# A change to a kernel

A Trainium2 kernel in raw Bass. Each change is traced through the code before it is run; then its result is given, and at the end why.

## The inputs

The reference program's inputs, by name, type and shape:

~~~text
x: float32 [16, 256, 512]
ctx_512: float32 [16, 256, 256]
fside_BxSxS_0: float32 [16, 256, 256]
L0_xattn_a_ln1_g: float32 [512]
L0_xattn_a_ln1_b: float32 [512]
L0_xattn_a_ln2_g: float32 [256]
L0_xattn_a_ln2_b: float32 [256]
L0_xattn_a_Wq: float32 [512, 512]
L0_xattn_a_bq: float32 [512]
L0_xattn_a_Wk: float32 [256, 512]
L0_xattn_a_bk: float32 [512]
L0_xattn_a_Wv: float32 [256, 512]
L0_xattn_a_bv: float32 [512]
L0_xattn_a_Wo: float32 [512, 512]
L0_xattn_a_bo: float32 [512]
L0_xattn_v_ln1_g: float32 [512]
L0_xattn_v_ln1_b: float32 [512]
L0_xattn_v_ln2_g: float32 [256]
L0_xattn_v_ln2_b: float32 [256]
L0_xattn_v_Wq: float32 [512, 512]
L0_xattn_v_bq: float32 [512]
L0_xattn_v_Wk: float32 [256, 512]
L0_xattn_v_bk: float32 [512]
L0_xattn_v_Wv: float32 [256, 512]
L0_xattn_v_bv: float32 [512]
L0_xattn_v_Wo: float32 [512, 512]
L0_xattn_v_bo: float32 [512]
L0_xattn_ln_g: float32 [512]
L0_xattn_ln_b: float32 [512]
L0_xattn_fc_W: float32 [512, 512]
L0_xattn_fc_b: float32 [512]
~~~

## The kernel

This version passes the check below. Parts that the changes do not touch are left out, as marked.

~~~python
from contextlib import ExitStack
import concourse.bass as bass
from concourse import mybir
F32 = mybir.dt.float32
F32R = mybir.dt.float32r
ALU = mybir.AluOpType
ACT = mybir.ActivationFunctionType
AX_X = mybir.AxisListType.X
P = 128
EPS = 1e-5
MODS = ("a", "v")
VECTORS = [((m, n), f"L0_xattn_{MODS[m]}_{n}") for m in (0, 1) for n in ("ln1_g", "ln2_g", "bq", "bk", "bv")]
VECTORS += [(n, f"L0_xattn_{n}") for n in ("ln_g", "ln_b")]
NORM_ROWS = ("ln1_b", "ln1_g", "ln2_b", "ln2_g")
def build(nc, a):
    B, S, D = a["x"].shape
    D2 = a["ctx_512"].shape[2]
    E = a["L0_xattn_a_Wq"].shape[1]
    DC, EC, D2C = D // P, E // P, D2 // P
    T = S // P
    TILES = 2 * T
    PAIRS = B // 2
    ROWS = TILES * P
    SCALE = float(E) ** -0.5
# ... lines 25 to 29 left out
    def par(m, name):
        return a[f"L0_xattn_{MODS[m]}_{name}"]
    ctx = ExitStack()
    with ctx:
        def sb(name, shape, dt=F32, stack=ctx):
            return stack.enter_context(nc.sbuf_tensor(name, shape, dt))
        def sem(name):
            return ctx.enter_context(nc.semaphore(name))
        prod = [ctx.enter_context(nc.psum_tensor(f"prod{k}", [P, 512], F32)) for k in range(4)]
        turn = [ctx.enter_context(nc.psum_tensor(f"turn{k}", [P, 512], F32)) for k in range(4)]
# ... lines 40 to 45 left out
        c_row = sb("c_row", [P, D])
        f_row = sb("f_row", [P, D])
        ident = sb("ident", [P, P])
        ones = sb("ones", [P, P])
        vec = sb("vec", [P, 48])
# ... lines 51 to 84 left out
        WqT = [sb(f"WqT{m}", [P, EC, D], stack=first) for m in (0, 1)]
        M_scaled = sb("M_scaled", [P, 2, DC, D2], stack=first)
        bk_rep = sb("bk_rep", [P, 2, EC, P], stack=first)
        vec_rows = sb("vec_rows", [64, P], stack=first)
        norm_rows = sb("norm_rows", [P, 2, 2 * D + 2 * D2], stack=first)
        WkT_b2 = sb("WkT_b2", [P, 2, EC, D2], stack=first)
# ... lines 91 to 101 left out
        bo_v = sb("bo_v", [P, D], stack=second)
        b2_rows = sb("b2_rows", [P, 2, D2], stack=second)
        scratch = sb("scratch", [P, D2], stack=second)
        Wo = [sb(f"Wo{m}", [P, EC, D], stack=second) for m in (0, 1)]
        second.close()
        WvT = [x_res[:, 2 * m:2 * m + 2, :].rearrange("p n d -> p (n d)").rearrange("p (c e) -> p c e", c=EC)
               for m in (0, 1)]
        fcW = y
        WqT_b1 = probs[:].rearrange("p b m t s -> p (b m t s)").rearrange("p (c e) -> p c e", c=EC)
# ... lines 111 to 118 left out
        def vec_cols(key):
            at, c = vec_at[key]
            return vec[:, at:at + c]
        def col(kind, m, k0=0, k1=4):
            at = (kind * 2 + m) * 4
            return cols[:, at + k0:at + k1]
        def r0_col(m):
            return cols[:, 32 + m:33 + m]
        G1S, BQ, BK, BV = range(4)
        C_STEPS, F_STEPS = 2 + 2 * EC, 1 + DC
        b1_row, g1_row = [[norm_rows[:, m, k * D:(k + 1) * D] for m in (0, 1)] for k in (0, 1)]
        b2_row, g2_row = [[norm_rows[:, m, 2 * D + k * D2:2 * D + (k + 1) * D2] for m in (0, 1)] for k in (0, 1)]
        ld = {k: sem(k + "_loaded") for k in ("vec", "WqT0", "WqT1", "WkT0", "WkT1", "WvT0", "WvT1", "Wo0", "Wo1", "b2_rows",
                                              "fcW", "norm_rows0", "norm_rows1", "rows")}
        zeroed = sem("zeroed")
        ident_ready = sem("ident_ready")
        ones_ready = sem("ones_ready")
# ... lines 136 to 138 left out
        products = sem("products")
        sums = sem("sums")
        bias_cols = sem("bias_cols")
        bk_rep_ready = sem("bk_rep_ready")
        r0_sums = sem("r0_sums")
        dots = sem("dots")
        bv_ready = sem("bv_ready")
        row_sums = sem("row_sums")
# ... lines 147 to 157 left out
        rows_full = sem("rows_full")
        rows_ready = sem("rows_ready")
        fc_hi_done = sem("fc_hi_done")
        fc_lo_done = sem("fc_lo_done")
# ... lines 162 to 178 left out
        zc_full, zc_hi, zc_lo = sem("zc_full"), sem("zc_hi"), sem("zc_lo")
# ... lines 180 to 190 left out
        exp_done = sem("exp_done")
# ... lines 192 to 194 left out
        res_ready = sem("res_ready")
        y_ready = sem("y_ready")
# ... lines 197 to 204 left out
        def wait(eng, s, pair, per, n):
            v = pair * per + n
            if not isinstance(v, int) or v > 0:
                eng.wait_ge(s, v)
        def passes(hi_l, lo_l, hi_r, lo_r):
            return ((hi_l, hi_r), (hi_l, lo_r), (lo_l, hi_r))
        def steps(program):
            def run(eng):
                program(-1, False, True, True)
                program(0, True, True, True)
                with eng.Fori(1, PAIRS - 2) as i:
                    program(i, True, True, True)
                program(PAIRS - 2, True, True, False)
                program(PAIRS - 1, True, False, False)
            return run
        block = ctx.enter_context(nc.Block())
        @block.sync
        def _(sp):
            def load_x(p):
                for b in (0, 1):
                    sp.dma_start(x_in[:, b * T:(b + 1) * T, :].rearrange("p t d -> p (t d)"),
                                 x_rows[p, :, b, :]).then_inc(x_loaded, 16)
            def load_ctx(p, m):
                sp.dma_start(z2[:, m, :, :].rearrange("p (b t) d -> p b (t d)", b=2),
                             ctx_rows[m][p, :, :, :]).then_inc(ctx_loaded[m], 16)
            def load_res(p):
                for b in (0, 1):
                    sp.dma_start(x_res[:, b * T:(b + 1) * T, :].rearrange("p t d -> p (t d)"),
                                 x_rows[p, :, b, :]).then_inc(res_loaded, 16)
            def weight(dst, src, s):
                sp.dma_start(dst[:], src.rearrange("(c p) n -> p c n", p=P)).then_inc(s, 16)
            def row(dst, src, s):
                sp.dma_start(dst, src[None, :].to_broadcast([P, src.shape[0]])).then_inc(s, 16)
            sp.dma_start(vec_rows[0:NVEC, :], a["vectors"]).then_inc(ld["vec"], 16)
            for m in (0, 1):
                weight(WkT[m], a[f"WkT{m}"], ld[f"WkT{m}"])
                weight(WqT[m], a[f"WqT{m}"], ld[f"WqT{m}"])
                row(norm_rows[:, m, :], a["norm_rows"][m, :], ld[f"norm_rows{m}"])
                if m == 0:
                    load_x(0)
            for m in (0, 1):
                load_ctx(0, m)
            for m in (0, 1):
                weight(WvT[m], a[f"WvT{m}"], ld[f"WvT{m}"])
            for m in (0, 1):
                row(b2_rows[:, m, :], par(m, "ln2_b"), ld["b2_rows"])
            for m in (0, 1):
                weight(Wo[m], par(m, "Wo"), ld[f"Wo{m}"])
            row(c_row[:], par(0, "bo"), ld["rows"])
            row(bo_v[:], par(1, "bo"), ld["rows"])
            row(f_row[:], a["L0_xattn_fc_b"], ld["rows"])
            weight(fcW, a["L0_xattn_fc_W"], ld["fcW"])
            wait(sp, z1_ready, 0, 4, 4)
            load_x(1)
            def body(i, back, front, norms):
                X, Y, Z = i, i + 1, i + 2
                if norms:
                    wait(sp, zc_full, Y, 4, 4)
                    wait(sp, z2r_lo_done, Y, 2, 2)
                    for m in (0, 1):
                        load_ctx(Z, m)
                    if not isinstance(i, int) or i + 3 < PAIRS:
                        wait(sp, z1_ready, Z, 4, 4)
                        load_x(i + 3)
                if not back:
                    sp.wait_ge(WA_full, 4)
                    load_res(0)
                if back:
                    if front:
                        wait(sp, y_ready, X, 4, 4)
                        load_res(Y)
                    for b in (0, 1):
                        wait(sp, out_ready, X, 4, (b + 1) * T)
                        sp.dma_start(out_rows[X, :, b, :],
                                     y[:, b * T:(b + 1) * T, :].rearrange("p t d -> p (t d)")).then_inc(stored[b], 16)
# ... lines 280 to 289 left out
        def _(pe):
            def mm(out, l, r, start, stop):
                return nc.tensor.matmul(out, l, r, start=start, stop=stop)
# ... lines 293 to 307 left out
            for m in (0, 1):
                pe.wait_ge(bk_rep_ready, m + 1)
                for e in range(EC):
                    last = mm(turn[2 + m][:], bk_rep[:, m, e, :], WqT[m][:, e, :], e == 0, e == EC - 1)
                last.then_inc(w_full, 1)
            pe.wait_ge(M_lo_done, 2 * DC)
            pe.wait_ge(w_ready, 2)
            def key_terms():
                pe.wait_ge(ones_ready, 1)
                for m in (0, 1):
                    pe.wait_ge(bias_cols, 2 * m + 2)
                    for j in range(D2C):
                        for e in range(EC):
                            mm(prod[m][:, j:j + 1], WkT[m][:, e, j * P:(j + 1) * P], col(BQ, m, e, e + 1),
                               e == 0, e == EC - 1)
                    pe.wait_ge(r0_sums, m + 1)
                    mm(prod[m][:, 2:3], ones[:], r0_col(m), True, True).then_inc(u_full, 1)
            def output_weights():
                for m in (0, 1):
                    pe.wait_ge(ld[f"WvT{m}"], 16)
                    pe.wait_ge(ld[f"Wo{m}"], 16)
                    for j in range(D2C):
                        k = m * D2C + j
                        wait(pe, zc_lo, 0, 4, k + 1)
                        for e in range(EC):
                            last = mm(turn[k][:], WvT[m][:, e, j * P:(j + 1) * P], Wo[m][:, e, :], e == 0, e == EC - 1)
                        last.then_inc(WA_full, 1)
                wait(pe, exp_done, 0, 8, 2)
                pe.wait_ge(row_sums, C_STEPS)
                mm(prod[0][:], ones[:], c_row[:], True, True).then_inc(rows_full, 1)
            def linear_row():
                wait(pe, zc_lo, 1, 4, 4)
                pe.wait_ge(row_sums, C_STEPS + F_STEPS)
                mm(turn[3][:], ones[:], f_row[:], True, True).then_inc(rows_full, 1)
            def body(i, back, front, norms):
                X, Y = i, i + 1
                def turn_z1(k):
                    if k == 0:
                        wait(pe, z1_ready, Y, 4, 4)
                    wait(pe, pt_lo, X, 4, k + 1)
                    for n in range(TILES):
                        last = nc.tensor.transpose(turn[k][:, n * P:(n + 1) * P], z1[:, n, k * P:(k + 1) * P], ident[:])
                    last.then_inc(zx_full, 1)
                def context(k):
                    b, m = divmod(k, 2)
                    wait(pe, pt_lo, X, 4, k + 1)
                    wait(pe, out_ready, X - 1, 4, k + 1)
                    if isinstance(i, int) and (i, k) == (0, 0):
                        pe.wait_ge(rows_ready, 1)
                    if b == 0:
                        wait(pe, z2r_lo_done, X, 2, m + 1)
                    for j in range(D2C):
# ... lines 360 to 379 left out
                def turn_z2(k):
                    m, j = divmod(k, D2C)
                    wait(pe, z2_ready, Y, 8, 4 * m + 4)
                    wait(pe, zx_lo, Y, 4, k + 1)
                    for n in range(TILES):
                        last = nc.tensor.transpose(turn[k][:, n * P:(n + 1) * P], z2[:, m, n, j * P:(j + 1) * P], ident[:])
                    last.then_inc(zc_full, 1)
                def output(n):
                    b, t = divmod(n, T)
                    if t == 0:
                        wait(pe, c_lo, X, 4, 2 * b + 2)
                    if front:
                        wait(pe, t_lo, Y, 4, n + 1)
                    for m in (0, 1):
                        for j in range(D2C):
                            l = (cT_hi[:, b, m, j, t * P:(t + 1) * P], cT_lo[:, b, m, j, t * P:(t + 1) * P])
                            for q, (ll, rr) in enumerate(passes(*l, WA_hi[:, m, j, :], WA_lo[:, m, j, :])):
                                last = mm(prod[n][:], ll, rr, (m, j, q) == (0, 0, 0), (m, j, q) == (1, D2C - 1, 2))
                    last.then_inc(f_full, 1)
                def scores(k):
                    b, m = divmod(k, 2)
                    if k < 2:
                        wait(pe, t_lo, Y, 4, 2 * m + 2)
                        wait(pe, zc_lo, Y, 4, 2 * m + 2)
                    if back:
                        wait(pe, y_ready, X, 4, k + 1)
                    for t in range(T):
                        n = b * T + t
                        for j in range(D2C):
                            l = (tT_hi[:, m, j, n * P:(n + 1) * P], tT_lo[:, m, j, n * P:(n + 1) * P])
                            r = (z2T_hi[:, m, j, b * S:(b + 1) * S], z2T_lo[:, m, j, b * S:(b + 1) * S])
                            for q, (ll, rr) in enumerate(passes(*l, *r)):
                                last = mm(prod[k][:, t * S:(t + 1) * S], ll, rr, j == 0 and q == 0,
                                          j == D2C - 1 and q == 2)
                    last.then_inc(s_full, 1)
                def turn_y(n):
                    wait(pe, yn_ready, X, 4, n + 1)
                    if front:
                        wait(pe, zc_lo, Y, 4, n + 1)
                    if isinstance(i, int) and (i, n) == (0, 3):
                        pe.wait_ge(rows_ready, 2)
                    for c in range(DC):
                        last = nc.tensor.transpose(turn[n][:, c * P:(c + 1) * P], yn[:, n % 2, c * P:(c + 1) * P], ident[:])
                    last.then_inc(yt_full, 1)
                def linear(n):
                    wait(pe, yt_lo, X, 4, n + 1)
                    if front:
                        wait(pe, exp_done, Y, 8, 2 * n + 2)
                    for c in range(DC):
                        l = (share_hi[:, n, c * P:(c + 1) * P], share_lo[:, n, c * P:(c + 1) * P])
                        for q, (ll, rr) in enumerate(passes(*l, fc_hi[:, c, :], fc_lo[:, c, :])):
                            last = mm(prod[n][:], ll, rr, c == 0 and q == 0, c == DC - 1 and q == 2)
                    last.then_inc(h_full, 1)
# ... lines 433 to 457 left out
                        output(n)
                        if n >= 2:
                            turn_y(n - 2)
                if isinstance(i, int) and i == 0:
                    linear_row()
                for k in range(4):
                    if front:
                        scores(k)
# ... lines 466 to 480 left out
        def _(act):
            def hi(out, in_, **kw):
                return nc.scalar.activation(out, in_, ACT.Identity if "bias" in kw else ACT.Copy, **kw)
            def hi_M(m, j):
                act.wait_ge(M_scaled_done, m * DC + j + 1)
                hi(M_hi[:, m, j, :], M_scaled[:, m, j, :]).then_inc(M_hi_done, 1)
            for m in (0, 1):
                for kind, at in ((BK, 0), (BQ, 1)):
                    act.wait_ge(products, 2 * m + at + 1)
                    for e in range(EC):
                        slot = WkT_b2[:, m, e, :] if kind == BK else WqT_b1[:, e, :]
                        nc.scalar.activation(slot, slot, ACT.Copy, accum_out=col(kind, m, e, e + 1)).then_inc(sums, 1)
                    for j in (2 * at, 2 * at + 1):
                        hi_M(m, j)
                    if kind == BK:
                        act.wait_ge(ones_ready, 1)
                        act.wait_ge(bias_cols, 2 * m + 1)
                        for e in range(EC):
                            last = hi(bk_rep[:, m, e, :], ones[:], scale=col(BK, m, e, e + 1))
                        last.then_inc(bk_rep_ready, 1)
            def output_constants():
                act.wait_ge(ld["fcW"], 16)
                for c in range(DC):
                    hi(fc_hi[:, c, :], fcW[:, c, :], scale=vec_cols("ln_g")[:, c:c + 1]).then_inc(fc_hi_done, 1)
                for m in (0, 1):
                    for j in range(D2C):
                        k = m * D2C + j
                        act.wait_ge(WA_full, k + 1)
                        hi(WA_hi[:, m, j, :], turn[k][:], scale=vec_cols((m, "ln2_g"))[:, j:j + 1]).then_inc(WA_hi_done, 1)
            def body(i, back, front, norms):
                X, Y = i, i + 1
                def sum_product(k):
                    n, m = divmod(k, 2)
                    slot = probs[:, k % 4 // 2, k % 2, :, :].rearrange("p t s -> p (t s)")
                    wait(act, r_product, Y, 8, k + 1)
                    nc.scalar.activation(slot, slot, ACT.Copy, accum_out=r_sum[:, n, m:m + 1]).then_inc(r_summed, 1)
                def hi_y(n):
                    wait(act, yt_full, X, 4, n + 1)
                    hi(share_hi[:, n, :], turn[n][:]).then_inc(yt_hi, 1)
                def exp(k):
                    b, m = divmod(k, 2)
                    wait(act, bias_ready, Y, 4, k + 1)
                    for t in range(T):
                        nc.scalar.activation(probs[:, b, m, t, :], prod[k][:, t * S:(t + 1) * S], ACT.Exp,
                                             bias=exp_bias[:, b, m, t:t + 1],
                                             accum_out=exp_sum[:, b, m, t:t + 1]).then_inc(exp_done, 1)
                def normalise(k):
                    b, m = divmod(k, 2)
                    wait(act, inv_ready, Y, 4, k + 1)
                    for t in range(T):
                        nc.scalar.activation(probs[:, b, m, t, :], probs[:, b, m, t, :], ACT.Copy,
                                             scale=exp_inv[:, b, m, t:t + 1]).then_inc(probs_ready, 1)
# ... lines 533 to 543 left out
                if front:
                    for k in range(4):
                        m, j = divmod(k, D2C)
                        if j == 0:
                            wait(act, z2_ready, Y, 8, 4 * m + 4)
                            hi(z2r_hi[:, m, :, :].rearrange("p n d -> p (n d)"),
                               z2[:, m, :, :].rearrange("p n d -> p (n d)")).then_inc(z2r_hi_done, 1)
                        wait(act, t_full, Y, 4, k + 1)
                        hi(tT_hi[:, m, j, :], prod[k][:], bias=u_col[:, m, j:j + 1]).then_inc(t_hi, 1)
                        wait(act, zc_full, Y, 4, k + 1)
                        hi(z2T_hi[:, m, j, :], turn[k][:]).then_inc(zc_hi, 1)
                        sum_product(k + 4)
                if back:
                    for n in range(3):
                        hi_y(n)
                if front:
                    exp(0)
                if back:
                    hi_y(3)
                if front:
# ... lines 564 to 568 left out
                    normalise(2)
                    normalise(3)
                    if not back:
                        output_constants()
                    for k in range(4):
                        wait(act, pt_full, Y, 4, k + 1)
                        hi(share_hi[:, k, :], turn[k][:]).then_inc(pt_hi, 1)
            steps(body)(act)
        @block.vector
        def _(dve):
            def lo(out, in_, h):
                return nc.vector.tensor_tensor(out, in_, h.bitcast(F32), ALU.subtract)
            def lo_scaled(out, in_, s, h):
                return nc.vector.scalar_tensor_tensor(out, in_, s, h.bitcast(F32), ALU.mult, ALU.subtract)
            def x_bn_stats(p):
                wait(dve, x_loaded, p, 32, 32)
                for n in range(TILES):
                    nc.vector.bn_stats(x_bn[:, n, :], x_in[:, n, :]).then_inc(x_bn_done, 1)
            def x_bn_wait(p):
                wait(dve, x_bn_done, p, 4, 4)
            def x_bn_aggr():
                for n in range(TILES):
                    nc.vector.bn_aggr(x_mv[:, n, :], x_bn[:, n, :]).then_inc(x_stats, 1)
            def norm_x(p, n):
                wait(dve, x_rstd_done, p, 1, 1)
                nc.vector.tensor_scalar(z1[:, n, :], x_in[:, n, :], x_mv[:, n, 0:1], x_rstd[:, n:n + 1],
                                        ALU.subtract, ALU.mult).then_inc(z1_ready, 1)
            def ctx_bn_stats(p, m):
                wait(dve, ctx_loaded[m], p, 16, 16)
                for n in range(TILES):
                    nc.vector.bn_stats(ctx_bn[:, m, n, :], z2[:, m, n, :]).then_inc(ctx_bn_done, 1)
            def ctx_bn_wait(p, m):
                wait(dve, ctx_bn_done, p, 8, 4 * m + 4)
            def ctx_bn_aggr(m):
                for n in range(TILES):
                    nc.vector.bn_aggr(ctx_mv[:, m, n, :], ctx_bn[:, m, n, :]).then_inc(ctx_stats, 1)
            def norm_ctx(p, m):
                wait(dve, ctx_rstd_done, p, 2, m + 1)
                for n in range(TILES):
                    nc.vector.tensor_scalar(z2[:, m, n, :], z2[:, m, n, :], ctx_mv[:, m, n, 0:1],
                                            ctx_rstd[:, m, n:n + 1], ALU.subtract, ALU.mult).then_inc(z2_ready, 1)
# ... lines 610 to 616 left out
            def lo_M(k):
                m, j = divmod(k, DC)
                dve.wait_ge(M_hi_done, k + 1)
                lo(M_lo[:, m, j, :], M_scaled[:, m, j, :], M_hi[:, m, j, :]).then_inc(M_lo_done, 1)
# ... lines 621 to 634 left out
            for k in range(DC, 2 * DC):
                lo_M(k)
            for m in (0, 1):
                dve.wait_ge(w_full, m + 1)
                nc.vector.scalar_tensor_tensor(w_row[:, m, :], turn[2 + m][:], SCALE, g1_row[m], ALU.mult,
                                               ALU.mult).then_inc(w_ready, 1)
            for m in (0, 1):
                dve.wait_ge(bias_cols, 2 * m + 2)
                nc.vector.tensor_tensor_reduce(r0_scratch[:, m, :], col(BK, m), col(BQ, m), 1.0, 0.0, ALU.mult, ALU.add,
                                               r0_col(m)).then_inc(r0_sums, 1)
            for m in (0, 1):
                ctx_bn_stats(0, m)
                ctx_bn_wait(0, m)
                ctx_bn_aggr(m)
            for m in (0, 1):
                norm_ctx(0, m)
            def key_terms():
                for m in (0, 1):
                    dve.wait_ge(u_full, m + 1)
                    for n in range(TILES):
                        nc.vector.tensor_scalar(r0[:, n, m:m + 1], prod[m][:, 2:3], SCALE, None, ALU.mult)
                    nc.vector.scalar_tensor_tensor(u_col[:, m, :], prod[m][:, 0:D2C], SCALE, vec_cols((m, "ln2_g")),
                                                   ALU.mult, ALU.mult).then_inc(u_ready, 1)
            row_steps = [0]
            def row_step(op, *args):
                if row_steps[0]:
                    dve.wait_ge(row_sums, row_steps[0])
                op(*args).then_inc(row_sums, 1)
                row_steps[0] += 1
            def value_bias():
                dve.wait_ge(ld["b2_rows"], 32)
                for m in (0, 1):
                    dve.wait_ge(ld[f"WvT{m}"], 16)
                    for e in range(EC):
                        if m + e:
                            dve.wait_ge(dots, m * EC + e)
                        nc.vector.tensor_tensor_reduce(scratch[:], WvT[m][:, e, :], b2_rows[:, m, :], 1.0, 0.0, ALU.mult,
                                                       ALU.add, col(BV, m, e, e + 1)).then_inc(dots, 1)
                    dve.wait_ge(dots, (m + 1) * EC)
                    nc.vector.tensor_tensor(col(BV, m), col(BV, m), vec_cols((m, "bv")), ALU.add).then_inc(bv_ready, 1)
            def output_row():
                dve.wait_ge(ld["rows"], 48)
                row_step(nc.vector.tensor_tensor, c_row[:], c_row[:], bo_v[:], ALU.add)
                row_step(nc.vector.tensor_scalar, c_row[:], c_row[:], 1.0 / P, None, ALU.mult)
                for m in (0, 1):
                    dve.wait_ge(ld[f"Wo{m}"], 16)
                    dve.wait_ge(bv_ready, m + 1)
                    for e in range(EC):
                        row_step(nc.vector.scalar_tensor_tensor, c_row[:], Wo[m][:, e, :], col(BV, m, e, e + 1),
                                 c_row[:], ALU.mult, ALU.add)
            def linear_constants():
                row_step(nc.vector.tensor_scalar, f_row[:], f_row[:], 1.0 / P, None, ALU.mult)
                for c in range(DC):
                    row_step(nc.vector.scalar_tensor_tensor, f_row[:], fcW[:, c, :], vec_cols("ln_b")[:, c:c + 1],
                             f_row[:], ALU.mult, ALU.add)
                    dve.wait_ge(fc_hi_done, c + 1)
                    lo_scaled(fc_lo[:, c, :], fcW[:, c, :], vec_cols("ln_g")[:, c:c + 1], fc_hi[:, c, :]).then_inc(fc_lo_done, 1)
            def output_weights():
                for m in (0, 1):
                    for j in range(D2C):
                        k = m * D2C + j
                        dve.wait_ge(WA_hi_done, k + 1)
                        lo_scaled(WA_lo[:, m, j, :], turn[k][:], vec_cols((m, "ln2_g"))[:, j:j + 1],
                                  WA_hi[:, m, j, :]).then_inc(WA_lo_done, 1)
                dve.wait_ge(rows_full, 1)
                nc.vector.tensor_copy(c_row[:], prod[0][:]).then_inc(rows_ready, 1)
            def body(i, back, front, norms):
                X, Y, Z = i, i + 1, i + 2
                for k in range(4):
                    if front:
                        wait(dve, zx_hi, Y, 4, k + 1)
                        lo(z1T_lo[:, k, :], turn[k][:], z1T_hi[:, k, :]).then_inc(zx_lo, 1)
                    if back:
                        b, m = divmod(k, 2)
# ... lines 709 to 715 left out
                if front:
                    for k in range(4):
# ... lines 718 to 725 left out
                            x_bn_aggr()
                        wait(dve, zc_hi, Y, 4, k + 1)
                        lo(z2T_lo[:, m, j, :], turn[k][:], z2T_hi[:, m, j, :]).then_inc(zc_lo, 1)
                if isinstance(i, int) and i == 0:
                    linear_constants()
                def norm_x_tiles(n0, n1):
                    wait(dve, r_product, Y, 8, 8)
                    for n in range(n0, n1):
                        norm_x(Z, n)
                if norms and back:
                    norm_x_tiles(0, TILES - 1)
                if not back:
                    value_bias()
                def norm_y(n):
                    wait(dve, y_rstd_done, X, 4, n + 1)
                    if n >= 2:
                        wait(dve, yt_full, X, 4, n - 1)
                    nc.vector.tensor_scalar(yn[:, n % 2, :], y[:, n, :], y_mv[:, n, 0:1], y_rstd[:, n:n + 1],
                                            ALU.subtract, ALU.mult).then_inc(yn_ready, 1)
                def lo_y(n):
                    wait(dve, yt_hi, X, 4, n + 1)
                    lo(share_lo[:, n, :], turn[n][:], share_hi[:, n, :]).then_inc(yt_lo, 1)
                def invert(k):
                    b, m = divmod(k, 2)
                    wait(dve, exp_done, Y, 8, 2 * k + 2)
                    nc.vector.reciprocal(exp_inv[:, b, m, :], exp_sum[:, b, m, :]).then_inc(inv_ready, 1)
                def row_max(k):
                    b, m = divmod(k, 2)
                    wait(dve, s_full, Y, 4, k + 1)
                    nc.vector.tensor_reduce(neg_max[:, b, m, :], prod[k][:].rearrange("p (t s) -> p t s", t=T),
                                            AX_X, ALU.max, negate=True).then_inc(max_ready, 1)
                if back:
                    for n in range(4):
# ... lines 759 to 766 left out
                        wait(dve, y_bn_done, X, 4, n + 1)
                        if n == 0 and norms:
                            norm_x(Z, TILES - 1)
                        if isinstance(i, int) and (i, n) == (0, 3):
                            dve.wait_ge(rows_full, 2)
                            nc.vector.tensor_copy(f_row[:], turn[3][:]).then_inc(rows_ready, 1)
                        if n > 0:
                            norm_y(n - 1)
                        nc.vector.bn_aggr(y_mv[:, n, :], y_bn[:, n, :]).then_inc(y_stats, 1)
# ... lines 776 to 781 left out
                    row_max(1)
                if back:
                    lo_y(3)
                if front:
                    invert(0)
                    row_max(2)
                    invert(1)
                    row_max(3)
                if not back:
                    invert(2)
                    invert(3)
                    output_row()
                    output_weights()
                    norm_x_tiles(0, TILES)
                for n in range(4):
                    if norms and n < 2:
                        ctx_bn_stats(Z, n)
                        ctx_bn_wait(Z, n)
                    if front and back and n < 2:
                        invert(n + 2)
# ... lines 802 to 818 left out
        def _(pool):
# ... lines 820 to 826 left out
            def rstd(ve, out, mv, width, stats, stats_at, ve_done, ve_at, done):
                wait(pool, stats, *stats_at)
                nc.gpsimd.tensor_tensor(ve, mv, eps[:, 0:width], ALU.add).then_inc(ve_done, 1)
                wait(pool, ve_done, *ve_at)
                nc.gpsimd.tensor_tensor(out, ve, minus_half[:, 0:width], ALU.pow).then_inc(done, 1)
            def rstd_x(p):
                rstd(x_ve[:], x_rstd[:], x_mv[:, :, 1], TILES, x_stats, (p, 4, 4), x_ve_done, (p, 1, 1), x_rstd_done)
            def rstd_ctx(p, m):
                rstd(ctx_ve[:, m, :], ctx_rstd[:, m, :], ctx_mv[:, m, :, 1], TILES, ctx_stats, (p, 8, 4 * m + 4),
                     ctx_ve_done, (p, 2, m + 1), ctx_rstd_done)
            def product(kind, m):
                pool.wait_ge(ld[f"norm_rows{m}"], 16)
                if kind == BK:
                    pool.wait_ge(ld[f"WkT{m}"], 16)
                    out, weight, row = WkT_b2[:, m, :, :], WkT[m][:], b2_row[m]
                else:
                    pool.wait_ge(ld[f"WqT{m}"], 16)
                    if m:
                        pool.wait_ge(sums, 2 * EC)
                    out, weight, row = WqT_b1, WqT[m][:], b1_row[m]
                nc.gpsimd.tensor_tensor(out, weight, row[:, None, :].to_broadcast(list(weight.shape)),
                                        ALU.mult).then_inc(products, 1)
            def bias_column(kind, m, name, n):
                pool.wait_ge(sums, (n + 1) * EC)
                nc.gpsimd.tensor_tensor(col(kind, m), col(kind, m), vec_cols((m, name)), ALU.add).then_inc(bias_cols, 1)
            pool.wait_ge(vec_ready, 1)
            product(BK, 0)
            product(BQ, 0)
            bias_column(BK, 0, "bk", 0)
            product(BK, 1)
            bias_column(BQ, 0, "bq", 1)
            rstd_x(0)
            product(BQ, 1)
            bias_column(BK, 1, "bk", 2)
            bias_column(BQ, 1, "bq", 3)
            rstd_ctx(0, 0)
            rstd_ctx(0, 1)
            pool.wait_ge(w_ready, 2)
            def body(i, back, front, norms):
                X, Y, Z = i, i + 1, i + 2
                if front:
                    wait(pool, z1_ready, Y, 4, 4)
                    for k in range(2 * TILES):
                        n, m = divmod(k, 2)
                        if k < 4:
                            wait(pool, pt_full, X, 4, k + 1)
                        else:
                            wait(pool, r_summed, Y, 8, k - 3)
                        nc.gpsimd.tensor_tensor(probs[:, k % 4 // 2, k % 2, :, :].rearrange("p t s -> p (t s)"),
                                                z1[:, n, :], w_row[:, m, :], ALU.mult).then_inc(r_product, 1)
                if back:
                    wait(pool, res_loaded, X, 32, 32)
                    if isinstance(i, int) and i == 0:
                        pool.wait_ge(rows_ready, 1)
                    for n in range(TILES):
                        nc.gpsimd.tensor_tensor(x_res[:, n, :], x_res[:, n, :], c_row[:], ALU.add).then_inc(res_ready, 1)
                if norms:
                    rstd_x(Z)
                if front:
                    for m in (0, 1):
                        wait(pool, z2r_hi_done, Y, 2, m + 1)
                        nc.gpsimd.tensor_tensor(z2r_lo[:, m, :, :].rearrange("p n d -> p (n d)"),
                                                z2[:, m, :, :].rearrange("p n d -> p (n d)"),
                                                z2r_hi[:, m, :, :].rearrange("p n d -> p (n d)").bitcast(F32),
                                                ALU.subtract).then_inc(z2r_lo_done, 1)
                if back:
                    for n in range(TILES):
                        rstd(y_ve[:, n:n + 1], y_rstd[:, n:n + 1], y_mv[:, n, 1:2], 1, y_stats, (X, 4, n + 1),
                             y_ve_done, (X, 4, n + 1), y_rstd_done)
                if front:
                    wait(pool, r_summed, Y, 8, 8)
                    if not back:
                        pool.wait_ge(u_ready, 2)
                    nc.gpsimd.tensor_tensor(r_sb[:], r_sum[:], r0[:], ALU.add).then_inc(r_ready, 1)
                    wait(pool, r_ready, Y, 1, 1)
                    for k in range(4):
                        b, m = divmod(k, 2)
                        wait(pool, max_ready, Y, 4, k + 1)
                        r = r_sb[:, b * T:(b + 1) * T, m]
                        nc.gpsimd.tensor_tensor(neg_top[:, b, m, :], neg_max[:, b, m, :], r, ALU.subtract).then_inc(top_ready, 1)
                        wait(pool, top_ready, Y, 4, k + 1)
                        nc.gpsimd.tensor_tensor(exp_bias[:, b, m, :], neg_top[:, b, m, :], r, ALU.add).then_inc(bias_ready, 1)
                if back:
                    if isinstance(i, int) and i == 0:
                        pool.wait_ge(rows_ready, 2)
                    for n in range(TILES):
                        wait(pool, yn_ready, X, 4, n + 1)
                        nc.gpsimd.tensor_tensor(y[:, n, :], y[:, n, :], f_row[:], ALU.add).then_inc(yf_ready, 1)
                if norms:
                    for m in (0, 1):
                        rstd_ctx(Z, m)
            steps(body)(pool)
def kernel(**inputs):
# ... lines 920 to 932 left out
    for name, value in laid.items():
        v = _np.ascontiguousarray(value)
        arrays[f"in_{name}_dram"] = v
        aps[name] = nc.dram_tensor(f"in_{name}_dram", v.shape, _mybir.dt.from_np(v.dtype), kind="ExternalInput").ap()
    aps["out"] = nc.dram_tensor("out_0_dram", inputs["x"].shape, _mybir.dt.float32, kind="ExternalOutput").ap()
# ... lines 938 to 941 left out
~~~

## The check

Each version is built for the chip and then run in the instruction-level simulator with its race detector on. The run must end, and the outputs must be finite and agree with the reference within bounds. A version can fail by a data race, a semaphore race, a deadlock, NaN or inf, wrong values, a read of memory that it has not written, or a refusal by the build. The simulator fills memory that was never written with NaN and refuses most reads of bytes that still belong to an earlier tile. The race detector takes semaphore waits and drains, with what follows from them, as order. Queue order serves between TensorE's matmuls and transposes, except in the row-tile case below; on another engine it does not order a compute instruction's write after an earlier compute instruction's read, whatever the distance. It also counts as data races, when nothing orders them, two engines on one PSUM bank and 32-partition quadrant, reads included; two matmuls from different row tiles of one tiling mode into one bank and quadrant; and two Pool instructions in which different Q7 cores both read or both write the same 16 partitions, the cores being counted from each operand's start partition. A wait on an engine's compute instruction covers its earlier compute instructions. Most reads of SBUF or PSUM bytes last written under another tensor's name are refused, padding included.

## Change 1, to the kernel above

~~~diff
--- before.py
+++ after.py
@@ -128,7 +128,7 @@
         C_STEPS, F_STEPS = 2 + 2 * EC, 1 + DC
         b1_row, g1_row = [[norm_rows[:, m, k * D:(k + 1) * D] for m in (0, 1)] for k in (0, 1)]
         b2_row, g2_row = [[norm_rows[:, m, 2 * D + k * D2:2 * D + (k + 1) * D2] for m in (0, 1)] for k in (0, 1)]
-        ld = {k: sem(k + "_loaded") for k in ("vec", "WqT0", "WqT1", "WkT0", "WkT1", "WvT0", "WvT1", "Wo0", "Wo1", "b2_rows",
+        ld = {k: sem(k + "_loaded") for k in ("vec", "WqT0", "WqT1", "WkT0", "WkT1", "WvT0", "WvT1", "Wo0", "Wo1", "b2_rows", "fc_b",
                                               "fcW", "norm_rows0", "norm_rows1", "rows")}
         zeroed = sem("zeroed")
         ident_ready = sem("ident_ready")
@@ -238,22 +238,23 @@
             sp.dma_start(vec_rows[0:NVEC, :], a["vectors"]).then_inc(ld["vec"], 16)
             for m in (0, 1):
                 weight(WkT[m], a[f"WkT{m}"], ld[f"WkT{m}"])
-                weight(WqT[m], a[f"WqT{m}"], ld[f"WqT{m}"])
+                if m == 0:
+                    weight(WqT[m], a[f"WqT{m}"], ld[f"WqT{m}"])
                 row(norm_rows[:, m, :], a["norm_rows"][m, :], ld[f"norm_rows{m}"])
-                if m == 0:
-                    load_x(0)
+            weight(WqT[1], a["WqT1"], ld["WqT1"])
+            load_x(0)
             for m in (0, 1):
                 load_ctx(0, m)
             for m in (0, 1):
                 weight(WvT[m], a[f"WvT{m}"], ld[f"WvT{m}"])
             for m in (0, 1):
                 row(b2_rows[:, m, :], par(m, "ln2_b"), ld["b2_rows"])
+            row(f_row[:], a["L0_xattn_fc_b"], ld["fc_b"])
+            weight(fcW, a["L0_xattn_fc_W"], ld["fcW"])
             for m in (0, 1):
                 weight(Wo[m], par(m, "Wo"), ld[f"Wo{m}"])
             row(c_row[:], par(0, "bo"), ld["rows"])
             row(bo_v[:], par(1, "bo"), ld["rows"])
-            row(f_row[:], a["L0_xattn_fc_b"], ld["rows"])
-            weight(fcW, a["L0_xattn_fc_W"], ld["fcW"])
             wait(sp, z1_ready, 0, 4, 4)
             load_x(1)
             def body(i, back, front, norms):
@@ -315,7 +316,7 @@
             def key_terms():
                 pe.wait_ge(ones_ready, 1)
                 for m in (0, 1):
-                    pe.wait_ge(bias_cols, 2 * m + 2)
+                    pe.wait_ge(bias_cols, m + 3)
                     for j in range(D2C):
                         for e in range(EC):
                             mm(prod[m][:, j:j + 1], WkT[m][:, e, j * P:(j + 1) * P], col(BQ, m, e, e + 1),
@@ -333,12 +334,10 @@
                             last = mm(turn[k][:], WvT[m][:, e, j * P:(j + 1) * P], Wo[m][:, e, :], e == 0, e == EC - 1)
                         last.then_inc(WA_full, 1)
                 wait(pe, exp_done, 0, 8, 2)
-                pe.wait_ge(row_sums, C_STEPS)
+                pe.wait_ge(row_sums, F_STEPS + C_STEPS)
                 mm(prod[0][:], ones[:], c_row[:], True, True).then_inc(rows_full, 1)
-            def linear_row():
-                wait(pe, zc_lo, 1, 4, 4)
-                pe.wait_ge(row_sums, C_STEPS + F_STEPS)
-                mm(turn[3][:], ones[:], f_row[:], True, True).then_inc(rows_full, 1)
+                wait(pe, exp_done, 0, 8, 4)
+                mm(prod[1][:], ones[:], f_row[:], True, True).then_inc(rows_full, 1)
             def body(i, back, front, norms):
                 X, Y = i, i + 1
                 def turn_z1(k):
@@ -352,8 +351,8 @@
                     b, m = divmod(k, 2)
                     wait(pe, pt_lo, X, 4, k + 1)
                     wait(pe, out_ready, X - 1, 4, k + 1)
-                    if isinstance(i, int) and (i, k) == (0, 0):
-                        pe.wait_ge(rows_ready, 1)
+                    if isinstance(i, int) and i == 0 and k < 2:
+                        pe.wait_ge(rows_ready, k + 1)
                     if b == 0:
                         wait(pe, z2r_lo_done, X, 2, m + 1)
                     for j in range(D2C):
@@ -416,8 +415,6 @@
                     wait(pe, yn_ready, X, 4, n + 1)
                     if front:
                         wait(pe, zc_lo, Y, 4, n + 1)
-                    if isinstance(i, int) and (i, n) == (0, 3):
-                        pe.wait_ge(rows_ready, 2)
                     for c in range(DC):
                         last = nc.tensor.transpose(turn[n][:, c * P:(c + 1) * P], yn[:, n % 2, c * P:(c + 1) * P], ident[:])
                     last.then_inc(yt_full, 1)
@@ -458,8 +455,6 @@
                         output(n)
                         if n >= 2:
                             turn_y(n - 2)
-                if isinstance(i, int) and i == 0:
-                    linear_row()
                 for k in range(4):
                     if front:
                         scores(k)
@@ -484,29 +479,43 @@
             def hi_M(m, j):
                 act.wait_ge(M_scaled_done, m * DC + j + 1)
                 hi(M_hi[:, m, j, :], M_scaled[:, m, j, :]).then_inc(M_hi_done, 1)
-            for m in (0, 1):
-                for kind, at in ((BK, 0), (BQ, 1)):
-                    act.wait_ge(products, 2 * m + at + 1)
-                    for e in range(EC):
-                        slot = WkT_b2[:, m, e, :] if kind == BK else WqT_b1[:, e, :]
-                        nc.scalar.activation(slot, slot, ACT.Copy, accum_out=col(kind, m, e, e + 1)).then_inc(sums, 1)
-                    for j in (2 * at, 2 * at + 1):
-                        hi_M(m, j)
-                    if kind == BK:
-                        act.wait_ge(ones_ready, 1)
-                        act.wait_ge(bias_cols, 2 * m + 1)
-                        for e in range(EC):
-                            last = hi(bk_rep[:, m, e, :], ones[:], scale=col(BK, m, e, e + 1))
-                        last.then_inc(bk_rep_ready, 1)
-            def output_constants():
+            def sum_products(kind, m, n):
+                act.wait_ge(products, n)
+                for e in range(EC):
+                    slot = WkT_b2[:, m, e, :] if kind == BK else WqT_b1[:, e, :]
+                    nc.scalar.activation(slot, slot, ACT.Copy, accum_out=col(kind, m, e, e + 1)).then_inc(sums, 1)
+            def repeat_bk(m):
+                act.wait_ge(ones_ready, 1)
+                act.wait_ge(bias_cols, m + 1)
+                for e in range(EC):
+                    last = hi(bk_rep[:, m, e, :], ones[:], scale=col(BK, m, e, e + 1))
+                last.then_inc(bk_rep_ready, 1)
+            sum_products(BK, 0, 1)
+            hi_M(0, 0)
+            hi_M(0, 1)
+            sum_products(BK, 1, 2)
+            repeat_bk(0)
+            hi_M(0, 2)
+            hi_M(0, 3)
+            sum_products(BQ, 0, 3)
+            repeat_bk(1)
+            for j in range(DC):
+                hi_M(1, j)
+            sum_products(BQ, 1, 4)
+            def hi_fc():
                 act.wait_ge(ld["fcW"], 16)
                 for c in range(DC):
                     hi(fc_hi[:, c, :], fcW[:, c, :], scale=vec_cols("ln_g")[:, c:c + 1]).then_inc(fc_hi_done, 1)
+            def hi_WA():
                 for m in (0, 1):
                     for j in range(D2C):
                         k = m * D2C + j
                         act.wait_ge(WA_full, k + 1)
                         hi(WA_hi[:, m, j, :], turn[k][:], scale=vec_cols((m, "ln2_g"))[:, j:j + 1]).then_inc(WA_hi_done, 1)
+            def rows_c_f():
+                for k, row in enumerate((c_row, f_row)):
+                    act.wait_ge(rows_full, k + 1)
+                    nc.scalar.activation(row[:], prod[k][:], ACT.Copy).then_inc(rows_ready, 1)
             def body(i, back, front, norms):
                 X, Y = i, i + 1
                 def sum_product(k):
@@ -556,6 +565,8 @@
                 if back:
                     for n in range(3):
                         hi_y(n)
+                if not back:
+                    hi_fc()
                 if front:
                     exp(0)
                 if back:
@@ -569,10 +580,12 @@
                     normalise(2)
                     normalise(3)
                     if not back:
-                        output_constants()
+                        hi_WA()
                     for k in range(4):
                         wait(act, pt_full, Y, 4, k + 1)
                         hi(share_hi[:, k, :], turn[k][:]).then_inc(pt_hi, 1)
+                    if not back:
+                        rows_c_f()
             steps(body)(act)
         @block.vector
         def _(dve):
@@ -635,19 +648,19 @@
             for k in range(DC, 2 * DC):
                 lo_M(k)
             for m in (0, 1):
+                ctx_bn_stats(0, m)
+                ctx_bn_wait(0, m)
+                ctx_bn_aggr(m)
+            for m in (0, 1):
                 dve.wait_ge(w_full, m + 1)
                 nc.vector.scalar_tensor_tensor(w_row[:, m, :], turn[2 + m][:], SCALE, g1_row[m], ALU.mult,
                                                ALU.mult).then_inc(w_ready, 1)
             for m in (0, 1):
-                dve.wait_ge(bias_cols, 2 * m + 2)
+                norm_ctx(0, m)
+            for m in (0, 1):
+                dve.wait_ge(bias_cols, m + 3)
                 nc.vector.tensor_tensor_reduce(r0_scratch[:, m, :], col(BK, m), col(BQ, m), 1.0, 0.0, ALU.mult, ALU.add,
                                                r0_col(m)).then_inc(r0_sums, 1)
-            for m in (0, 1):
-                ctx_bn_stats(0, m)
-                ctx_bn_wait(0, m)
-                ctx_bn_aggr(m)
-            for m in (0, 1):
-                norm_ctx(0, m)
             def key_terms():
                 for m in (0, 1):
                     dve.wait_ge(u_full, m + 1)
@@ -661,32 +674,41 @@
                     dve.wait_ge(row_sums, row_steps[0])
                 op(*args).then_inc(row_sums, 1)
                 row_steps[0] += 1
-            def value_bias():
-                dve.wait_ge(ld["b2_rows"], 32)
-                for m in (0, 1):
+            def value_bias(k):
+                m, half = divmod(k, 2)
+                if k == 0:
+                    dve.wait_ge(ld["b2_rows"], 32)
+                if half == 0:
                     dve.wait_ge(ld[f"WvT{m}"], 16)
-                    for e in range(EC):
-                        if m + e:
-                            dve.wait_ge(dots, m * EC + e)
-                        nc.vector.tensor_tensor_reduce(scratch[:], WvT[m][:, e, :], b2_rows[:, m, :], 1.0, 0.0, ALU.mult,
-                                                       ALU.add, col(BV, m, e, e + 1)).then_inc(dots, 1)
+                for e in (2 * half, 2 * half + 1):
+                    if m + e:
+                        dve.wait_ge(dots, m * EC + e)
+                    nc.vector.tensor_tensor_reduce(scratch[:], WvT[m][:, e, :], b2_rows[:, m, :], 1.0, 0.0, ALU.mult,
+                                                   ALU.add, col(BV, m, e, e + 1)).then_inc(dots, 1)
+                if half:
                     dve.wait_ge(dots, (m + 1) * EC)
                     nc.vector.tensor_tensor(col(BV, m), col(BV, m), vec_cols((m, "bv")), ALU.add).then_inc(bv_ready, 1)
-            def output_row():
-                dve.wait_ge(ld["rows"], 48)
-                row_step(nc.vector.tensor_tensor, c_row[:], c_row[:], bo_v[:], ALU.add)
-                row_step(nc.vector.tensor_scalar, c_row[:], c_row[:], 1.0 / P, None, ALU.mult)
-                for m in (0, 1):
+            def linear_row(c):
+                if c == 0:
+                    dve.wait_ge(ld["fc_b"], 16)
+                    row_step(nc.vector.tensor_scalar, f_row[:], f_row[:], 1.0 / P, None, ALU.mult)
+                    dve.wait_ge(ld["fcW"], 16)
+                row_step(nc.vector.scalar_tensor_tensor, f_row[:], fcW[:, c, :], vec_cols("ln_b")[:, c:c + 1],
+                         f_row[:], ALU.mult, ALU.add)
+            def output_row(k):
+                m, half = divmod(k, 2)
+                if k == 0:
+                    dve.wait_ge(ld["rows"], 32)
+                    row_step(nc.vector.tensor_tensor, c_row[:], c_row[:], bo_v[:], ALU.add)
+                    row_step(nc.vector.tensor_scalar, c_row[:], c_row[:], 1.0 / P, None, ALU.mult)
+                if half == 0:
                     dve.wait_ge(ld[f"Wo{m}"], 16)
                     dve.wait_ge(bv_ready, m + 1)
-                    for e in range(EC):
-                        row_step(nc.vector.scalar_tensor_tensor, c_row[:], Wo[m][:, e, :], col(BV, m, e, e + 1),
-                                 c_row[:], ALU.mult, ALU.add)
-            def linear_constants():
-                row_step(nc.vector.tensor_scalar, f_row[:], f_row[:], 1.0 / P, None, ALU.mult)
+                for e in (2 * half, 2 * half + 1):
+                    row_step(nc.vector.scalar_tensor_tensor, c_row[:], Wo[m][:, e, :], col(BV, m, e, e + 1),
+                             c_row[:], ALU.mult, ALU.add)
+            def lo_fc():
                 for c in range(DC):
-                    row_step(nc.vector.scalar_tensor_tensor, f_row[:], fcW[:, c, :], vec_cols("ln_b")[:, c:c + 1],
-                             f_row[:], ALU.mult, ALU.add)
                     dve.wait_ge(fc_hi_done, c + 1)
                     lo_scaled(fc_lo[:, c, :], fcW[:, c, :], vec_cols("ln_g")[:, c:c + 1], fc_hi[:, c, :]).then_inc(fc_lo_done, 1)
             def output_weights():
@@ -696,8 +718,6 @@
                         dve.wait_ge(WA_hi_done, k + 1)
                         lo_scaled(WA_lo[:, m, j, :], turn[k][:], vec_cols((m, "ln2_g"))[:, j:j + 1],
                                   WA_hi[:, m, j, :]).then_inc(WA_lo_done, 1)
-                dve.wait_ge(rows_full, 1)
-                nc.vector.tensor_copy(c_row[:], prod[0][:]).then_inc(rows_ready, 1)
             def body(i, back, front, norms):
                 X, Y, Z = i, i + 1, i + 2
                 for k in range(4):
@@ -726,16 +746,18 @@
                             x_bn_aggr()
                         wait(dve, zc_hi, Y, 4, k + 1)
                         lo(z2T_lo[:, m, j, :], turn[k][:], z2T_hi[:, m, j, :]).then_inc(zc_lo, 1)
+                        if not back:
+                            value_bias(k)
+                            linear_row(k)
                 if isinstance(i, int) and i == 0:
-                    linear_constants()
+                    lo_fc()
+                    dve.wait_ge(fc_lo_done, DC)
                 def norm_x_tiles(n0, n1):
                     wait(dve, r_product, Y, 8, 8)
                     for n in range(n0, n1):
                         norm_x(Z, n)
                 if norms and back:
                     norm_x_tiles(0, TILES - 1)
-                if not back:
-                    value_bias()
                 def norm_y(n):
                     wait(dve, y_rstd_done, X, 4, n + 1)
                     if n >= 2:
@@ -767,9 +789,6 @@
                         wait(dve, y_bn_done, X, 4, n + 1)
                         if n == 0 and norms:
                             norm_x(Z, TILES - 1)
-                        if isinstance(i, int) and (i, n) == (0, 3):
-                            dve.wait_ge(rows_full, 2)
-                            nc.vector.tensor_copy(f_row[:], turn[3][:]).then_inc(rows_ready, 1)
                         if n > 0:
                             norm_y(n - 1)
                         nc.vector.bn_aggr(y_mv[:, n, :], y_bn[:, n, :]).then_inc(y_stats, 1)
@@ -782,17 +801,21 @@
                     row_max(1)
                 if back:
                     lo_y(3)
+                if not back:
+                    output_row(0)
                 if front:
                     invert(0)
                     row_max(2)
                     invert(1)
                     row_max(3)
                 if not back:
+                    norm_x_tiles(0, TILES)
                     invert(2)
+                    output_row(1)
                     invert(3)
-                    output_row()
+                    output_row(2)
+                    output_row(3)
                     output_weights()
-                    norm_x_tiles(0, TILES)
                 for n in range(4):
                     if norms and n < 2:
                         ctx_bn_stats(Z, n)
@@ -842,7 +865,7 @@
                 else:
                     pool.wait_ge(ld[f"WqT{m}"], 16)
                     if m:
-                        pool.wait_ge(sums, 2 * EC)
+                        pool.wait_ge(sums, 3 * EC)
                     out, weight, row = WqT_b1, WqT[m][:], b1_row[m]
                 nc.gpsimd.tensor_tensor(out, weight, row[:, None, :].to_broadcast(list(weight.shape)),
                                         ALU.mult).then_inc(products, 1)
@@ -851,16 +874,16 @@
                 nc.gpsimd.tensor_tensor(col(kind, m), col(kind, m), vec_cols((m, name)), ALU.add).then_inc(bias_cols, 1)
             pool.wait_ge(vec_ready, 1)
             product(BK, 0)
+            product(BK, 1)
+            bias_column(BK, 0, "bk", 0)
             product(BQ, 0)
-            bias_column(BK, 0, "bk", 0)
-            product(BK, 1)
-            bias_column(BQ, 0, "bq", 1)
+            bias_column(BK, 1, "bk", 1)
             rstd_x(0)
             product(BQ, 1)
-            bias_column(BK, 1, "bk", 2)
-            bias_column(BQ, 1, "bq", 3)
+            bias_column(BQ, 0, "bq", 2)
             rstd_ctx(0, 0)
             rstd_ctx(0, 1)
+            bias_column(BQ, 1, "bq", 3)
             pool.wait_ge(w_ready, 2)
             def body(i, back, front, norms):
                 X, Y, Z = i, i + 1, i + 2
~~~

### Trace

1. The diff, in order:
   - `ld` gains `fc_b`.
   - SP reorders `WqT1`, `load_x(0)`, `f_row` and `fcW`. `f_row` now signals `fc_b`.
   - PE `key_terms` waits `bias_cols` at m + 3.
   - PE `output_weights` waits `row_sums` 15 and sends the f row through `prod[1]`. `linear_row` (`turn[3]`) goes.
   - `context(0)` and `context(1)` wait `rows_ready` 1 and 2. The wait in `turn_y(3)` goes.
   - ACT reorders the bias sums and `hi_M`, moves `hi_fc` ahead of `exp(0)`, and copies both rows out.
   - DVE moves `ctx_bn_stats` ahead of the `w_row` step and `r0` after `norm_ctx`. It splits `value_bias`, `linear_row` and `output_row`, adds a wait on `fc_lo_done`, and moves `norm_x_tiles` up.
   - Pool reorders products and bias columns, with `sums` 3 * EC.

2. Loads. Before `wait(sp, z1_ready, 0, 4, 4)` SP waits on nothing, so reordering its loads removes no wait. `rows` now has two DMAs, 32, and `output_row` waits 32. `fc_b` has one, 16, and `linear_row(0)` waits 16 before touching `f_row`. `fcW` is waited before `fcW[:, c, :]` is read. The counts agree.

3. Pool and ACT prelude, with EC = DC = 4 and D2C = 2 (four turn banks indexed `m * D2C + j`). Products are BK0 = 1, BK1 = 2, BQ0 = 3, BQ1 = 4, and ACT waits exactly those. `sums` reaches 4, 8, 12, 16. Bias columns n = 0..3 wait 4, 8, 12, 16, giving `bias_cols` 1 = BK0, 2 = BK1, 3 = BQ0, 4 = BQ1. `repeat_bk(m)` waits m + 1; `key_terms` and `r0` wait m + 3. BQ1 reuses `WqT_b1` after `sums` 12, when BQ0 has been read and rewritten by ACT. All match.

4. Can the prelude cycle? ACT's `repeat_bk(0)` needs Pool to pass product BK1 and `sums` 4. BQ0's sum needs product 3, issued after that. `repeat_bk(1)` needs `sums` 8, already given. All this precedes `rstd_x(0)` on Pool, so `hi_M(1, j)` does not depend on `rstd_x(0)`. `sum_products(BQ, 1, 4)` needs `rstd_x(0)`, hence `x_stats`. DVE needs M products and `M_hi` around there, and the `M_hi` copies are all earlier on ACT. `ctx_stats` now precede `w_full`; `rstd_ctx` comes before `bias_column(BQ, 1)`, and `norm_ctx` before DVE's wait for `bias_cols` 4. Pool's final `w_ready` wait has no reverse dependency. No cycle in the printed lines; lines 621 to 634 are left out.

5. A lost implication: `bk_rep_ready` 2 formerly followed `bias_cols` 3, which on Pool came after product BQ1. It now implies only BQ0. Can a buffer reusing `WqT1` or `norm_rows` be written while Pool reads them? ACT issues body work only after waiting `products` 4. DVE waits `bias_cols` 4 before leaving its prelude. Pool waits `sums` 16 before writing `probs`, which also holds `WqT_b1`. Only `ctx_bn`, `ctx_mv`, `w_row` and `z2` are written by DVE earlier. `z2` is loaded by SP at the start without a wait. The allocation lines of the others are left out; a residual risk.

6. Another weakened implication: `bk_rep_ready` 2 formerly followed `hi_M(1, 1)`, M_scaled 6, and now follows `hi_M(0, 3)`, M_scaled 4. PE then writes `turn[3]`. Which M products used that bank is left out (293 to 307). Through `bk_rep_ready`, the first `w` write, to `turn[2]`, formerly rested on M_scaled 2 alone, so the bank clearance probably comes from elsewhere. Not closed by a printed line.

7. Row sums. `linear_row(0)` makes two steps, the rest three: 5 = F_STEPS. `output_row(0)` makes four, the other three two each: 10 = C_STEPS. Each step after the first waits its predecessor's count, so read-after-write on DVE is semaphore-ordered, as the Trainium skill's VectorE page asks. PE waits 15, after both rows are final. `dots` waits are 1, 2, 3, 4, then 4..7, then 8; no scratch rewrite is unordered.

8. `prod[1]` for the f row. PE waits `exp_done` 4, so `exp(1)` has read the bank, and `exp(1)` came after `row_max(1)` through `max_ready` and `bias_ready`. The c row uses another bank. ACT waits `rows_full` 1 and 2, then rewrites `c_row` and `f_row`, whose last readers were those matmuls. PE's next use is held by `rows_ready` k + 1 in `context(k)`; the body is partly left out, though `out_ready` k + 1 there fits bank k. Pool waits `rows_ready` 1 before `c_row` and 2 before `f_row`. The bank rule of the Trainium skill's PSUM page is kept.

9. Does the new PE wait for 15 hang? DVE reaches `output_row(3)` after `invert(3)`, which needs `exp_done` 8 and so all scores. It does not need PE's row matmul. DVE's `output_weights` follows and needs `hi_WA`; ACT gets there after `normalise(3)`. ACT's `rows_c_f` comes after `pt_hi`, and `turn_probs` is left out, but PE's first printed need of `rows_ready` is in body 0. No cycle.

10. `norm_x_tiles` moved. It waits `r_product` 8, whose chain ends in ACT's `r_summed` 4, and `x_rstd_done`; neither needs the later inverts. SP's `load_res(0)` overwrites `x_res`, which holds `WvT`. SP has first waited `z1_ready` at 1 * 4 + 4 = 8. Does that still cover `value_bias`? Those reads now stand in the front loop, before `norm_x_tiles` on DVE, so completion of the norm covers them. `WA_full` 4 covers PE.

11. `fcW` is `y`. ACT reads it in `hi_fc`; DVE waits `fc_hi_done` 4 in `lo_fc`, then `fc_lo_done` 4, before writing `y` in body 0. `linear_row` reads are covered by the wait for `row_sums` 5. The earlier `fc_hi` write comes after ACT has waited `products` 4, `zx_full`, sent after PE waited `M_lo_done` and `w_ready`, and `t_full`, sent after PE's `key_terms`, so the first-stack readers are covered. Its old write was already unordered with `output_row` reading `bo_v` and `Wo`, so an overlap there is unlikely. PE's `linear` waits `yt_lo`, which DVE signals after `lo_fc`.

12. Removed pieces: DVE's two PSUM copies and `turn[3]`'s f row go together with the waits that guarded them. `rows_ready` has one incrementing engine, ACT, and `rows_full` one, PE, so no wait can be met by different increments.

13. Weighing: counts, queues and reuse close in the printed lines. The riskiest new access is the f row in `prod[1]`, closed by `wait(pe, exp_done, 0, 8, 4)` and `rows_ready` k + 1. The doubts are unseen allocations and the M bank map, where a race would be the likeliest failure. The forecast is a pass.

Verdict before the run: it passes the check (chance of passing: 80 in 100).

### Result

The version passed the check.

## Why change 1 passed

A near version failed with a data race:

~~~text
RaceCondition: Single-core race (core 0)
WRITE(y) without proper synchronization with prior op READ(y) which is DVE instruction #194, but this WRITE is only synchronized with DVE instructions through #186.
Prior Instruction I-2638 : DVE TensorScalarPtr wait:S[fc_hi_done]>=1 out=[dt.float32r@fc_lo_set:[[2048, 128], [1, 512]]] in=[dt.float32@y_set:[[2048, 128], [1, 512]], dt.float32@vec_set+36:[[48, 128], [1, 1]], dt.float32@fc_hi_set:[[2048, 128], [1, 512]]] op0=AluOpType.mult reverse0=False op1=AluOpType.subtract reverse1=False apply_transpose=False is_tensor_scalar_addr=False is_scalar_tensor_tensor=True is_tensor_tensor_scan=False negate_second_output=False  update:S[fc_lo_done]++1
[cut]
~~~

From that version to this one:

~~~diff
--- before.py
+++ after.py
@@ -752,4 +752,5 @@
                 if isinstance(i, int) and i == 0:
                     lo_fc()
+                    dve.wait_ge(fc_lo_done, DC)
                 def norm_x_tiles(n0, n1):
                     wait(dve, r_product, Y, 8, 8)
~~~

The tightest place is `y`, because `fcW = y`. The message's prior read is the first `lo_scaled` of `lo_fc` (wait `fc_hi_done`>=1, first 512 columns of `y`), DVE #194. The later write to `y` was ordered only through DVE #186. The message is cut before it names the writer; likely it is the body-0 write of tile 0, in left-out lines.

The deciding rule comes from the check: outside TensorE, queue order does not put a compute instruction's write after an earlier compute instruction's read. `dve.wait_ge(fc_hi_done, c + 1)` orders ACT's reads, not DVE's own. The one line that differs, `dve.wait_ge(fc_lo_done, DC)`, waits for all four subtracts before DVE goes on.

The kernel before the change had no such wait. There `linear_constants` interleaved `row_step` with `lo_scaled`: the row step of c = 2 waits for that of c = 1, which follows the c = 0 subtract and so covers it. Moving the row steps to `linear_row` in the first body removed that cover.

The moved `fcW` reads are held by `row_sums` 5, awaited at the first step of `output_row(0)`. The new row in `prod[1]` is held by the wait for `exp_done` 4 and by `rows_ready` 2 in `context(1)`.

On a chip. No chip run of this version is shown, and a pass in the simulator leaves that open.

The trace in hindsight. The forecast was right. Step 11 decided it: it names `fc_hi_done` 4, then `fc_lo_done` 4, ahead of the write to `y`. It does not say that moving the row steps made that wait necessary, and the write it orders is in left-out lines.

Step 5 is false in "Only `ctx_bn`, `ctx_mv`, `w_row` and `z2` are written by DVE earlier": before the wait for `bias_cols` 4, DVE also writes `M_lo`, and the m = 0 reduce, after `bias_cols` 3, writes `r0_scratch` and `r0_col(0)`.

Steps 4, 5, 6, 8 and 9 rested partly on left-out lines. Step 11's "an overlap there is unlikely" was a guess. The pass settles these doubts for the simulator.

To carry over. When accumulation steps that wait on their own engine are moved out of a loop, check which neighbouring reads those waits also covered, and whether a buffer alias such as `fcW = y` is rewritten on that engine afterwards.
